# A change to a kernel

A Trainium2 kernel in raw Bass. Each change is traced through the code before it is run; then its result is given, and at the end why.

## The inputs

From the reference program:

~~~python
kernel_name = 'mk_seq_preln_d4_jaxref_r8_49b393'
~~~

The reference program's inputs, by name, type and shape:

~~~text
L0_attn_x: float32 [2, 512, 256]
L0_attn_Wq: float32 [256, 2048]
L0_attn_bq: float32 [2048]
L0_attn_Wk: float32 [256, 2048]
L0_attn_bk: float32 [2048]
L0_attn_Wv: float32 [256, 2048]
L0_attn_bv: float32 [2048]
L0_attn_Wo: float32 [2048, 256]
L0_attn_bo: float32 [256]
L0_ffn_router: float32 [256, 8]
L0_ffn_w_up_gate: float32 [8, 256, 352]
L0_ffn_w_down: float32 [8, 176, 256]
L0_ffn_shared_w_up_gate: float32 [256, 1408]
L0_ffn_shared_w_down: float32 [704, 256]
L1_attn_ln1_w: float32 [256]
L1_attn_ln1_b: float32 [256]
L1_attn_ln2_w: float32 [256]
L1_attn_ln2_b: float32 [256]
L1_attn_time_decay: float32 [256]
L1_attn_time_first: float32 [256]
L1_attn_tmk: float32 [256]
L1_attn_tmv: float32 [256]
L1_attn_tmr: float32 [256]
L1_attn_Wk: float32 [256, 256]
L1_attn_Wv: float32 [256, 256]
L1_attn_Wr: float32 [256, 256]
L1_attn_Wo: float32 [256, 256]
L1_attn_cmk: float32 [256]
L1_attn_cmr: float32 [256]
L1_attn_Wck: float32 [1024, 256]
L1_attn_Wcv: float32 [256, 1024]
L1_attn_Wcr: float32 [256, 256]
L1_ffn_wg: float32 [256, 8]
L1_ffn_fc1_w: float32 [8, 256, 1024]
L1_ffn_fc1_b: float32 [8, 1024]
L1_ffn_fc2_w: float32 [8, 1024, 256]
L1_ffn_fc2_b: float32 [8, 256]
L2_attn_norm_w: float32 [256]
L2_attn_in_proj_w: float32 [1024, 256]
L2_attn_conv_w: float32 [512, 1, 4]
L2_attn_conv_b: float32 [512]
L2_attn_x_proj_w: float32 [33, 512]
L2_attn_dt_w: float32 [512, 1]
L2_attn_dt_b: float32 [512]
L2_attn_A_log: float32 [512, 16]
L2_attn_D_param: float32 [512]
L2_attn_out_proj_w: float32 [256, 512]
L2_ffn_w_gate_up: float32 [2048, 256]
L2_ffn_w_proj: float32 [256, 1024]
L3_attn_wq: float32 [256, 256]
L3_attn_wk: float32 [256, 64]
L3_attn_wv: float32 [256, 64]
L3_attn_wo: float32 [256, 256]
L3_ffn_Wr: float32 [16, 256]
L3_ffn_bias: float32 [16]
L3_ffn_Wg: float32 [16, 256, 128]
L3_ffn_Wu: float32 [16, 256, 128]
L3_ffn_Wd: float32 [16, 128, 256]
L3_ffn_sWg: float32 [256, 128]
L3_ffn_sWu: float32 [256, 128]
L3_ffn_sWd: float32 [128, 256]
~~~

## The kernel

This version passes the check below. Parts that the changes do not touch are left out, as marked.

~~~python
from contextlib import ExitStack
import concourse.bass as bass
from concourse import mybir
import numpy as np
F32 = mybir.dt.float32
F32R = mybir.dt.float32r
BF16 = mybir.dt.bfloat16
U32 = mybir.dt.uint32
ALU = mybir.AluOpType
ACT = mybir.ActivationFunctionType
AX = mybir.AxisListType
P = 128
BATCH, SEQ, DM = 2, 512, 256
TOK = BATCH * SEQ
TT = TOK // P
KT = DM // P
# ... lines 17 to 19 left out
HEADS0, DH0 = 16, 128
# ... lines 21 to 29 left out
        self.eng, self.sem, self.n = eng, sem, 0
    def step(self, ins):
        ins.then_inc(self.sem, 1)
        self.n = self.n + 1
    def sync(self):
        self.eng.wait_ge(self.sem, self.n)
def build(nc, t, out):
    ctx = ExitStack()
    with ctx:
        def sb(name, shape, dt=F32):
            return fixed.take(name, shape, dt)
        def sem(name):
            return ctx.enter_context(nc.semaphore(name))
        psum = ctx.enter_context(nc.psum_tensor("psum", [P, 8, 512], F32))
        bank = [psum[:, i, :] for i in range(8)]
        class Region:
            def __init__(self, start, size):
                self.start, self.at, self.end = start, start, start + size
            def take(self, name, shape, dt=F32):
                here = self.at
                self.at += (int(np.prod(shape[1:])) * mybir.dt.size(dt) + 31) // 32 * 32
                assert self.at <= self.end, (name, self.at - self.start)
                return nc.alloc_sbuf_tensor_at(name, shape, dt, offset=here)
            def fresh(self):
                return Region(self.start, self.end - self.start)
        base = (nc.sbuf_base + 63) // 64 * 64
        fixed = Region(base, 31 * 1024)
        w_even = Region(fixed.end, 26 * 1024)
        w_odd = Region(w_even.end, 52 * 1024 + 128)
        work = Region(w_odd.end, nc.sbuf_usable_end - w_odd.end)
        def early(n, least):
            return isinstance(n, int) and n < least
# ... lines 62 to 65 left out
        ones_col = sb("ones_col", [P, 1])
# ... lines 67 to 72 left out
        before = sb("before", [P, P], BF16)
        ones_bf = sb("ones_bf", [P, P], BF16)
# ... lines 75 to 80 stand in the diff
        meanvar = sb("meanvar", [P, TT, 2])
# ... lines 82 to 86 left out
        s_const = sem("built_by_pool")
# ... lines 88 to 93 left out
        s_norm = sem("ln_tile_normalised")
        s_turn = sem("ln_feature_tile_turned")
        s_xT0 = sem("ln_feature_tile0_ready")
        s_xT1 = sem("ln_feature_tile1_ready")
        s_out = sem("output_stored")
        w, we = work.fresh(), w_even.fresh()
# ... lines 100 to 105 stand in the diff
        CAUSAL = ST * (ST + 1) // 2 * P
        T_AT = {3: 0, 2: 512, 0: 896, 1: 1024}
# ... lines 108 to 113 stand in the diff
        RT = SEQ // HEADS0
        qo = w.take("qo", [DH0, HEADS0, TOK])
        q_by_column = qo[:].rearrange("p h (b l c) -> p b h l c", b=BATCH, l=RT, c=HEADS0)
        s_wq0 = [sem(f"a0_q_or_f1_fc1_weights_loaded{u}") for u in range(2)]
        s_wkv0 = [sem(f"a0_kv_or_f1_fc2_weights_loaded{u}") for u in range(2)]
        s_q_all = sem("a0_all_q_stored")
        s_wo0 = sem("a0_out_weights_loaded")
        s_q_mm, s_k_mm, s_v_mm = sem("a0_q_product"), sem("a0_k_product"), sem("a0_v_product")
        s_q, s_k, s_v = sem("a0_q_ready"), sem("a0_k_ready"), sem("a0_v_ready")
        s_sc = sem("a0_scores_product")
        s_nmax = sem("a0_max_ready")
# ... lines 125 to 132 left out
        s_res = sem("residual_added")
        ADDED = {"a0": 4, "f0": 8, "m1": 12, "f1": 16, "m2": 20, "f2": 24, "a3": 28, "f3": 32}
# ... lines 135 to 138 left out
                        sem("choice_ready"), sem("positions_product"), sem("weights_of_tokens_ready")]
# ... lines 140 to 146 stand in the diff
        s_wb = [sem(f"f0_rows_or_f3_shares_loaded{u}") for u in range(2)] + [sem("f3_shares_loaded2")]
# ... lines 148 to 177 left out
        def slotted(g, w, capacity):
# ... lines 179 to 181 left out
            g.out_rows = nc.dram_tensor(f"{g.name}_out_rows", (g.slots, DM), F32, kind="Internal").ap()
# ... lines 183 to 189 left out
        ffn0 = Layer()
        ffn0.name, ffn0.routed, ffn0.bank, ffn0.count_bank = "f0", 8, 3, 2
# ... lines 192 to 198 left out
        CAP0 = int(np.ceil(TOK * 2 / 8 * 1.25))
        TILES0 = [(c, min(P, CAP0 - c)) for c in range(0, CAP0, P)]
        w, wo_ = work.fresh(), w_odd.fresh()
# ... lines 202 to 213 stand in the diff
        hid0 = [w.take(f"f0_routed_hidden{u}", [P, 2, CAP0]) for u in range(2)]
        here = w.at
        rows0 = [w.take(f"f0_rows_in{u}", [P, len(TILES0), DM]) for u in range(4)]
        slots0 = [w.take(f"f0_slots{u}", [P, KT, CAP0]) for u in range(2)]
# ... lines 218 to 224 stand in the diff
        ffn0.steps += [(c, b, None) for c in range(3, CHUNKS0) for b in range(BATCH)]
        ffn0.piece = [e for e, _, _ in ffn0.steps]
        ffn0.pieces = list(range(CHUNKS0))
        ffn0.rows = [P] * (CHUNKS0 - 1) + [SHARED0 % P]
        ffn0.free = [None, None] + [max(s for s, e in enumerate(ffn0.piece) if e == c - 2) for c in range(2, CHUNKS0)]
# ... lines 230 to 240 left out
        def col_b(name, k):
            return cols_b[:, ROWS_B[name][0] + k:ROWS_B[name][0] + k + 1]
        decay = sb("decay", [P, KT])
        s_rows_b = sem("rows_b_or_f1_fc2_b_loaded")
        we, w = w_even.fresh(), work.fresh()
# ... lines 246 to 253 left out
        here = w.at
        xb = w.take("m1_normalised", [P, TT, DM])
        w.at = here
# ... lines 257 to 259 left out
        here = w.at
# ... lines 261 to 263 left out
        w.at = here
        ck, cr = (w.take(f"m1_c{c}", [P, KT, TOK]) for c in "kr")
        relu = [w.take(f"m1_relu{i}", [P, SEQ]) for i in range(4)]
        here = w.at
        kk, vv, sr = (w.take(f"m1_{c}", [P, KT, TOK]) for c in ("k", "v", "r"))
        bb = w.take("m1_den", [P, BATCH, SEQ + 1])
        w.at = here
# ... lines 271 to 305 left out
        ex.name, ex.routed, ex.bank, ex.count_bank = "f1", EXPERTS1, 7, 7
# ... lines 307 to 310 left out
        w, wo_ = work.fresh(), w_odd.fresh()
# ... lines 312 to 323 left out
        ROWS_OF = ((0, 1), (1, 2), (2, 4), (4, 8))
# ... lines 325 to 332 left out
        gthr = w.take("f2_group_threshold", [P, CHUNK6 // GROUP])
        gthr_neg = w.take("f2_group_threshold_neg", [P, CHUNK6 // GROUP])
        s_abs = sem("f2_rounded_ready")
        s_tern = sem("f2_ternary_ready")
        s_fc1, FC1_0 = s_wq0, 16 * (HEADS0 // 2)
        s_fc2, FC2_0 = s_wkv0, 32 * (HEADS0 // 2)
        CH2 = 2 * DM
        CT2 = CH2 // P
        STATE, TAPS = 16, 4
        w6 = w_odd.fresh()
        we, w = w_even.fresh(), work.fresh()
        in_raw = we.take("m2_in_raw", [P, 2 * CT2, DM])
        out_raw = we.take("m2_out_raw", [P, KT, CH2])
# ... lines 346 to 351 left out
        we = w_even.fresh()
# ... lines 353 to 359 left out
        dt_raw = w6.take("m2_dt_raw", [P, TOK])
        duB = w6.take("m2_b_inputT", [P, 2, TT, 2 * P])
        assert w6.at <= w6_t.start
        u2 = w.take("m2_u", [P, CT2, TOK])
        dt2 = w.take("m2_dt", [P, 2, TOK])
        du2 = w.take("m2_dtu", [P, 2, TOK])
        sz2 = w.take("m2_silu_z", [P, 2, TOK])
        xi2 = [w.take(f"m2_in{i}", [P, BATCH, TAPS - 1 + SEQ]) for i in range(2)]
        A2 = w.take("m2_A", [P, 2 * STATE + 1, 2])
        A_exp = w.take("m2_A_exp", [P, CT2, STATE])
        here = w.at
        xb2 = w.take("m2_normalised", [P, TT, DM])
        w.at = here
        tmp2 = [w.take(f"m2_tmp{i}", [P, 2, TOK]) for i in range(3)]
        w.at = here
# ... lines 375 to 391 left out
        s_bc = sem("m2_bc_steps")
        s_sp_arg = sem("m2_softplus_argument")
        s_sp_fn = sem("m2_softplus_function")
        s_dt = sem("m2_dt_ready")
        s_du, DU_0 = s_h0, 2 * ffn0.routed
# ... lines 397 to 399 left out
        s_cw = [sem(f"m2_c_spread{v}") for v in range(2)]
# ... lines 401 to 406 stand in the diff
        s_hc = sem("m2_state_c_ready")
        s_y_mm = sem("m2_state_summed")
        s_z_mm = sem("m2_z_product")
        s_sz = sem("m2_silu_z_ready")
        s_y5 = sem("m2_y_ready")
# ... lines 412 to 458 left out
        we = w_even.fresh()
# ... lines 460 to 510 left out
        ffn3 = Layer()
        EXPERTS3, HID3 = 16, 128
        w, wo_ = work.fresh(), w_odd.fresh()
        ffn3.gu = wo_.take("f3_gate_up", [P, KT, EXPERTS3 + 1, 2 * HID3])
        ffn3.dn = wo_.take("f3_down", [P, EXPERTS3 // 2 + 1, 2, DM])
        ffn3.s_w, ffn3.loads = s_wload, ffn0.loads + 15
        ffn3.x = [w.take(f"f3_x_{c}", [P, KT, TOK], F32R) for c in ("high", "low")]
        ffn3.w = [[w.take(f"f3_w_{c}{u}", [P, KT, 2 * HID3], F32R) for u in range(2)] for c in ("high", "low")]
# ... lines 519 to 525 stand in the diff
        ffn3.steps += [(e, b, b * EXPERTS3 + e) for b in range(BATCH) for e in range(EXPERTS3)]
        ffn3.pieces = [e for e, _, _ in ffn3.steps]
        ffn3.piece = list(range(len(ffn3.steps)))
        ffn3.rows = [P] * (EXPERTS3 + 1)
        ffn3.free = [None, None] + list(range(len(ffn3.steps) - 2))
        ffn3.name, ffn3.routed, ffn3.bank = "f3", EXPERTS3, 3
# ... lines 532 to 550 left out
        def _(sp):
# ... lines 552 to 555 left out
            sp.dma_start(rows_a[FC1B:FC1B + 64, :], t["L1_ffn_fc1_b"].rearrange("e (r c) -> (e r) c", c=P)).then_inc(s_rows, 16)
# ... lines 557 to 578 stand in the diff
                for u in range(2):
# ... lines 580 to 744 left out
        def _(pool):
# ... lines 746 to 808 left out
            def spread_and_states():
                pool.wait_ge(s_norm, TT * 8)
                pool.tensor_tensor(x[:], x[:], xn[:], ALU.add).then_inc(s_sum, 1)
                def state(N, v, i):
                    for c in range(2):
# ... lines 814 to 816 left out
                        if not early(N, 1):
                            pool.wait_ge(s_y_mm, 2 * N + c - 1)
# ... lines 819 to 830 stand in the diff
                for u in range(STACKS3):
# ... lines 832 to 834 left out
                for c in range(2):
                    for u in range(STACKS3):
                        rows = k_stack3[u][96:128]
                        ins = pool.affine_select(rows, rows.bitcast(F32), pattern=[[-1, REP3], [0, SEQ]], base=-REP3 * c,
                                                 channel_multiplier=1, compare_op=ALU.not_equal, fill=-1.0)
                        if c == 0:
                            ch.step(ins)
                        else:
                            ins.then_inc(s_clear3, 1)
# ... lines 844 to 855 stand in the diff
            ch.sync()
            pool.memset(hid0[1][:, 1, :], 0.0).then_inc(s_const, 1)
# ... lines 858 to 880 left out
        def _(pe):
            def ln_turn(n, src, m=None):
                for b in range(BATCH):
                    for k in range(KT):
                        for j in range(ST):
                            if k == 0:
                                pe.wait_ge(s_norm, TT * n + b * ST + j + 1)
# ... lines 888 to 890 left out
            def keep_busy(c, n):
                for _ in range(n):
                    pe.matmul(bank[c].rearrange("p (a c) -> p a c", a=ST), ident_bf[:], ones_bf[:].unsqueeze(1).broadcast_to([P, ST, P]),
                              start=True, stop=True)
            def busy_until_normalised(n, c, done=None, first=0, per=1):
                for j in range(4):
                    if done is not None:
                        pe.wait_ge(done, first + per * (j + 1))
                    keep_busy(c, 4)
                pe.wait_ge(s_var, BATCH * n + BATCH)
                keep_busy(c, 3)
                pe.wait_ge(s_rstd, BATCH * n + 1)
            pe.wait_ge(s_const, 1)
            pe.wait_ge(s_rows, 16 * 5)
            pe.transpose(bank[7][:, 0:112], rows_a[:], ident[0:112, 0:112]).then_inc(s_cols_mm, 1)
# ... lines 906 to 918 stand in the diff
                        s0 = b * SEQ + j * P
                        mm = pe.matmul(bank[2][:, j * P:(j + 1) * P], xnT[:, k, s0:s0 + P], wkv0[u][:, 1, k, :],
# ... lines 921 to 956 left out
            pe.wait_ge(s_xT0, 2)
# ... lines 958 to 970 stand in the diff
                queries(i)
            pe.wait_ge(s_q_all, 2 * HEADS0)
            kv(0, 0, 0, 0)
            def heads(i, last=False):
                for u in range(2):
                    for b in range(BATCH):
                        n = 4 * i + 2 * u + b
                        scores(n)
                        if not (last and u == 1 and b == 1):
                            nu, nb = (2 * u + b + 1) // 2, (b + 1) % 2
                            kv(n + 1, i + nu // 2, nu % 2, nb)
                        if not early(n, 1):
                            attend(n - 1, 1 - b)
                        turn_prob(n)
            heads(0)
            with pe.Fori(1, HEADS0 // 2 - 1) as i:
                heads(i)
            heads(HEADS0 // 2 - 1, last=True)
            attend(HEADS0 * BATCH - 1, 1)
            pe.wait_ge(s_wo0, 16)
            pe.wait_ge(s_o, HEADS0 * BATCH)
            for j in range(TT):
                o = bank[j // 2][:, (j % 2) * DM:(j % 2 + 1) * DM]
                pe.matmul(o, ones_row[:], bo_row[:], start=True, stop=False)
                for h in range(HEADS0):
                    mm = pe.matmul(o, qo[:, h, j * P:(j + 1) * P], wo0[:, h, :], start=False, stop=(h == HEADS0 - 1))
                if j % 2:
                    mm.then_inc(s_wo_mm, 1)
            def open_sums(c):
                pe.matmul(bank[c], ones_bf[0:1, :], zero_row[:], start=True, stop=True)
            def route(g, n):
                pe.wait_ge(s_xT0, 2 * n + 2)
                pe.wait_ge(s_xT1, 2 * n + 2)
# ... lines 1004 to 1229 left out
            def state_space2():
                pe.wait_ge(s_res, ADDED["f1"])
                pe.wait_ge(s_w1, LOADED["m2"])
                turn_weights(turns2)
                for c in range(CT2):
# ... lines 1235 to 1241 stand in the diff
                pe.wait_ge(s_xpT, 3)
# ... lines 1243 to 1258 left out
                for b in range(BATCH):
                    pe.wait_ge(s_bc, b + 1)
                    pe.matmul(bank[2 + b], dt_row[:], bcd[:, b * SEQ:(b + 1) * SEQ], start=True, stop=True).then_inc(s_ssm_mm, 1)
                for j in range(TT):
                    mm = pe.transpose(bank[0][:, j * 2 * STATE:(j + 1) * 2 * STATE], bcd[0:2 * STATE, j * P:(j + 1) * P],
                                      ident[0:2 * STATE, 0:2 * STATE])
# ... lines 1265 to 1272 stand in the diff
                def turn_back(half, n, c):
                    N = STATE * half + n
# ... lines 1275 to 1281 stand in the diff
                        for j in range(b * ST, (b + 1) * ST):
# ... lines 1283 to 1285 left out
                def add_state(half, n, c):
                    pe.wait_ge(s_hc, 2 * (STATE * half + n) + c + 1)
# ... lines 1288 to 1291 left out
                for half in range(2):
# ... lines 1293 to 1302 stand in the diff
                        if n:
                            add_state(half, n - 1, 1)
                        if n + 1 < STATE:
# ... lines 1306 to 1308 left out
                    pe.wait_ge(s_scan, 2 * STATE * (half + 1))
# ... lines 1310 to 1321 left out
                pe.wait_ge(s_y5, 4)
                out_product((0, 1), False)
                pe.wait_ge(s_y5, 7)
                out_product((2,), False)
                pe.wait_ge(s_y5, 8)
                out_product((3,), True)
# ... lines 1328 to 1338 stand in the diff
                    open_sums(c)
# ... lines 1340 to 1543 left out
        def _(act):
            def ln_copy(m):
                for b in range(BATCH):
# ... lines 1547 to 1553 stand in the diff
                        act.wait_ge(s_v_mm, n + 1)
                        act.copy(v0[:, b], bank[2][:].rearrange("p (j d) -> p j d", j=ST)).then_inc(s_v, 1)
                        for r, j in enumerate((3, 2, 0, 1)):
                            if j != 0:
                                act.wait_ge(s_nmax, 3 * n + min(r, 2) + 1)
                            act.activation(prob[:, T_AT[j]:T_AT[j] + (j + 1) * P],
                                           bank[3 + T_AT[j] // 512][:, T_AT[j] % 512:T_AT[j] % 512 + (j + 1) * P],
# ... lines 1561 to 1566 stand in the diff
                e = g.pieces[n]
                c = 2 * g.rows[e]
                act.copy(g.w[0][n % 2][:, :, 0:c], g.gu[:, :, e, 0:c]).then_inc(s_wh, 1)
            def wide_silu(g, s):
                act.wait_ge(s_wgu, g.step0 + s + 1)
                if s >= 2:
                    act.wait_ge(s_wh_mul, g.step0 + s - 1)
                r = g.rows[g.steps[s][0]]
                act.activation(g.silu[s % 2][0:r, :], bank[4 + 2 * (s % 2)][r % P:r % P + r], ACT.Silu).then_inc(s_wsilu, 1)
            def split_high(g, m, done):
                for b in range(BATCH):
                    o = slice(b * SEQ, (b + 1) * SEQ)
                    act.wait_ge(s_turn, KT * BATCH * m + KT * b + 1)
                    act.copy(xnT[:, 0, o], bank[2 * b]).then_inc(s_xT0, 1)
                    act.copy(g.x[0][:, 0, o], bank[2 * b]).then_inc(s_xhi, 1)
                    act.wait_ge(s_xT1, done + b + 1)
                    act.copy(g.x[0][:, 1, o], xnT[:, 1, o]).then_inc(s_xhi, 1)
# ... lines 1584 to 1662 left out
            def experts1():
# ... lines 1664 to 1669 left out
                def gelu(e):
                    if e >= 2:
                        act.wait_ge(s_eo_mm, SLOTS_1 + e - 1)
                    for c in range(4):
                        act.wait_ge(s_fc1_mm, FC1_1 + 4 * e + c + 1)
                        for m in range(2):
                            at = FC1B + MT * e + 2 * c + m
                            ins = act.activation(hid1[e % 2][:, 2 * c + m, :], bank[5 + c % 2][:, m * CAP1:(m + 1) * CAP1], ACT.Gelu,
                                                 bias=cols_a[:, at:at + 1])
# ... lines 1679 to 1684 left out
            def state_space2():
# ... lines 1686 to 1688 left out
                for b in range(BATCH):
                    act.wait_ge(s_turn, KT * BATCH * 5 + KT * b + 1)
                    act.mul(xnT[:, 0, b * SEQ:(b + 1) * SEQ], bank[2 * b], col_b("L2_attn_norm_w", 0)).then_inc(s_xT0, 1)
                act.wait_ge(s_xpT, 2)
                for c in range(CT2 + 1):
                    if c < CT2:
# ... lines 1695 to 1697 left out
                        act.copy(xi2[c % 2][:, :, TAPS - 1:], psum[:, 4 + 2 * (c % 2):6 + 2 * (c % 2), :]).then_inc(s_in, 1)
                        act.wait_ge(s_in, 2 * c + 1)
                        act.mul(u2[:, c].rearrange("p (b s) -> p b s", b=BATCH), xi2[c % 2][:, :, 0:SEQ], conv_w[:, c, 0:1]).then_inc(s_in, 1)
                    if c > 0:
                        act.wait_ge(s_conv, c)
                        act.activation(u2[:, c - 1], u2[:, c - 1], ACT.Silu, bias=col_b("L2_attn_conv_b", c - 1)).then_inc(s_u, 1)
                def decay_of(half, n, c):
                    N = STATE * half + n
# ... lines 1706 to 1712 stand in the diff
                    N = STATE * half + n
# ... lines 1714 to 1719 left out
                    for j in range(b * ST, min((b + 1) * ST, SCALED)):
                        ins = act.mul(duB[:, n % 2, j, :], duT[:, j, :], bc_cols[:, j, n:n + 1])
                    ins.then_inc(s_duB, 1)
# ... lines 1723 to 1727 left out
                for half in range(2):
                    act.wait_ge(s_sp_arg, 1)
                    for c in range(2):
# ... lines 1731 to 1750 stand in the diff
                    act.wait_ge(s_bc, BATCH + 1)
# ... lines 1752 to 1754 left out
                    for n in range(STATE):
                        if n:
                            decay_of(half, n, 0)
                        if n + 1 < STATE:
                            scale_input(half, n + 1, 1)
                        if n:
# ... lines 1761 to 1768 stand in the diff
                for n, (dst, bank_, scale) in enumerate(QK3):
                    act.wait_ge(s_qk3_mm, n + 1)
                    act.activation(dst[0], bank[bank_][0:dst[0].shape[0]], ACT.Copy, scale=scale).then_inc(s_high3, 1)
                def exponent(n, i):
                    t_, heads = JOBS3[i]
# ... lines 1774 to 1779 left out
                for n in range(UNITS3 + 2):
                    if 2 <= n:
# ... lines 1782 to 1784 left out
                        act.copy(pvT3[:], bank[6]).then_inc(s_pvT3, 1)
# ... lines 1786 to 1834 left out
        def _(dve):
# ... lines 1836 to 1894 left out
            def heads(i, last=False):
                for u in range(2):
                    for b in range(BATCH):
                        n = 4 * i + 2 * u + b
                        for r, j in enumerate((3, 2, 0, 1)):
                            if j != 0:
                                dve.wait_ge(s_sc, 3 * n + min(r, 2) + 1)
                            o = bank[3 + T_AT[j] // 512][:, T_AT[j] % 512:T_AT[j] % 512 + (j + 1) * P]
                            ins = dve.tensor_reduce(nmax[:, j:j + 1], o, AX.X, ALU.max, negate=True)
                            if j != 2:
                                ins.then_inc(s_nmax, 1)
                        if not (last and u == 1 and b == 1):
                            keys(2 * i + (2 * u + b + 1) // 2, n + 1, (b + 1) % 2)
                        dve.wait_ge(s_exp, 4 * n + 4)
                        dve.reciprocal(rinv[:], rsum[:]).then_inc(s_inv, 1)
                        dve.wait_ge(s_inv, n + 1)
                        for r, j in enumerate((3, 2, 0, 1)):
                            o = prob[:, T_AT[j]:T_AT[j] + (j + 1) * P]
                            ins = dve.tensor_scalar(o, o, rinv[:, j:j + 1], None, ALU.mult)
                        ins.then_inc(s_prob, 1)
                        if not early(n, 1):
                            output(2 * i + (2 * u + b + 1) // 2 - 1, n - 1, 1 - b)
                        dve.wait_ge(s_pT_mm, 3 * n + 3)
                        dve.tensor_copy(probT[:, 512:1024], bank[7][:])
                        dve.tensor_copy(probT[:, 1024:1280], bank[5][:, 256:]).then_inc(s_pT1, 1)
# ... lines 1920 to 2251 left out
            def state_space2():
# ... lines 2253 to 2270 left out
                for c in range(CT2):
                    o = u2[:, c].rearrange("p (b s) -> p b s", b=BATCH)
                    dve.wait_ge(s_in, 2 * c + 2)
                    for j in range(1, TAPS):
                        if j > 1:
                            ch.sync()
                        ins = dve.scalar_tensor_tensor(o, xi2[c % 2][:, :, j:j + SEQ], conv_w[:, c, j:j + 1], o, ALU.mult, ALU.add)
# ... lines 2278 to 2285 left out
                def state(half, n):
# ... lines 2287 to 2289 left out
                    for c in range(2):
                        dve.wait_ge(s_B_mm, 2 * N + c + 1)
                        dve.wait_ge(s_dec, 2 * N + c + 1)
                        if N:
                            dve.wait_ge(s_hc, 2 * N + c - 1)
                        for b in range(BATCH):
                            ins = dve.tensor_tensor_scan(h2[c][:, b], dec2[c][:, b], bank[4 + 2 * c + b], 0.0, ALU.mult, ALU.add)
                        ins.then_inc(s_scan, 1)
                def skip_sums(half):
                    for c in range(2):
                        o = u2[:, 2 * half + c].rearrange("p (b s) -> p b s", b=BATCH)
                        dve.wait_ge(s_y_mm, 2 * STATE * (half + 1) - 1 + c)
                        dve.scalar_tensor_tensor(o, o, col_b("L2_attn_D_param", 2 * half + c), psum[:, 2 * c:2 * c + 2, :],
                                                 ALU.mult, ALU.add).then_inc(s_y5, 1)
                for half in range(2):
                    t1, t2, t3 = tmp2
                    if half == 0:
                        for b in range(BATCH):
                            dve.wait_ge(s_ssm_mm, BATCH + b + 1)
                            ins = dve.tensor_copy(dt_raw[:, b * SEQ:(b + 1) * SEQ], bank[2 + b])
                            if b == 0:
                                ch.step(ins)
# ... lines 2312 to 2347 stand in the diff
                    dve.wait_ge(s_duT, DUT_0 + 4 * half + 4)
                    for j in range(ST, TT):
                        ins = dve.tensor_scalar(duB[:, 0, j, :], duT[:, j, :], bc_cols[:, j, 0:1], None, ALU.mult)
# ... lines 2351 to 2360 stand in the diff
                for c in range(4):
                    o = x[:, 2 * c:2 * c + 2, :]
                    dve.wait_ge(s_o5_mm, c + 1)
                    dve.tensor_tensor(o, o, bank[4 + c].rearrange("p (j d) -> p j d", j=2), ALU.add).then_inc(s_res, 1)
            state_space2()
            def ternary2():
                layernorm(8, x, xn, s_res, ADDED["f1"] + 1)
                for b in range(BATCH):
                    for k in range(KT):
                        dve.wait_ge(s_xhi, 4 + 2 * b + k + 1)
                        o = slice(b * SEQ, (b + 1) * SEQ)
                        dve.tensor_tensor(x_lo[:, k, o], bank[2 * b + k], x_hi[:, k, o].bitcast(F32), ALU.subtract).then_inc(s_xlo, 1)
                for n in range(BATCH * MT):
# ... lines 2374 to 2380 left out
                    dve.tensor_tensor(h_lo[i][:], h6[i][:], h_hi[i][:].bitcast(F32), ALU.subtract).then_inc(s_hlo, 1)
# ... lines 2382 to 2386 left out
                for j in range(TT):
                    ins = dve.scalar_tensor_tensor(x[:, j, :], bank[j // 2][:, (j % 2) * DM:(j % 2 + 1) * DM], inv6[:, j:j + 1],
# ... lines 2389 to 2514 left out
~~~

## The check

Each version is built for the chip and then run in the instruction-level simulator with its race detector on. The run must end, and the outputs must be finite and agree with the reference within bounds. A version can fail by a data race, a semaphore race, a deadlock, NaN or inf, wrong values, a read of memory that it has not written, or a refusal by the build. The simulator fills memory that was never written with NaN and refuses most reads of bytes that still belong to an earlier tile.

## Change 1, to the kernel above

~~~diff
--- before.py
+++ after.py
@@ -75,6 +75,7 @@
         zero_row = sb("zero_row", [1, 512], BF16)
         expert_no = sb("expert_no", [P, 16])
         x = sb("x", [P, TT, DM])
+        x_low0 = Region(fixed.at, KT * TOK * 4).take("a0_x_low", [P, KT, TOK], F32R)
         xn = sb("xn", [P, TT, DM])
         xnT = sb("xnT", [P, KT, TOK])
         stats = sb("stats", [P, TT, 6])
@@ -100,6 +101,8 @@
         wq0 = [we.take(f"wq0_{u}", [P, KT, DH0]) for u in range(2)]
         wkv0 = [we.take(f"wkv0_{u}", [P, 2, KT, DH0]) for u in range(2)]
         wo0 = we.take("wo0", [DH0, HEADS0, DM])
+        w_high0, w_low0 = ([we.take(f"a0_w_{c}{u}", [P, KT, DH0], F32R) for u in range(2)] for c in ("high", "low"))
+        SPLIT_Q0 = KT + HEADS0 - 2
         qT = w.take("qT", [DH0, SEQ])
         kT = w.take("kT", [DH0, SEQ])
         v0 = w.take("v0", [P, BATCH, ST, DH0])
@@ -108,6 +111,7 @@
         S_AT = {0: 0, 1: 512, 3: 896, 2: 1024}
         prob = w.take("prob", [P, CAUSAL])
         probT = w.take("probT", [P, CAUSAL])
+        wq_next0 = [prob[:, u * KT * DH0:(u + 1) * KT * DH0].rearrange("p (k d) -> p k d", k=KT) for u in range(2)]
         nmax = w.take("nmax", [P, ST])
         rsum = w.take("rsum", [P, ST])
         rinv = w.take("rinv", [P, ST])
@@ -140,7 +144,7 @@
         s_xhi = sem("x_high_ready")
         s_xlo = sem("x_low_ready")
         s_wload = sem("wide_weights_loaded")
-        s_wh, s_wl = sem("wide_weights_high_ready"), sem("wide_weights_low_ready")
+        s_wh, s_wl = sem("a0_or_wide_weights_high_ready"), sem("a0_or_wide_weights_low_ready")
         s_wgu, s_wsilu = sem("wide_gate_up_product"), sem("wide_silu_ready")
         s_wh_mul, s_wdown = sem("wide_hidden_ready"), sem("wide_down_product")
         WB = 3
@@ -202,12 +206,15 @@
         ffn0.gu = wo_.take("f0_shared_gate_up", [P, KT, CHUNKS0, 2 * P])
         ffn0.dn = wo_.take("f0_shared_down", [P, CHUNKS0 // 2, 2, DM])
         gu0 = wo_.take("f0_gate_up", [P, KT, ffn0.routed, PACK0])
-        eo0 = [wo_.take(f"f0_out{u}", [P, len(TILES0), DM]) for u in range(2)]
         ffn0.x = [w.take(f"f0_x_{c}", [P, KT, TOK], F32R) for c in ("high", "low")]
         ffn0.w = [[w.take(f"f0_w_{c}{u}", [P, KT, 2 * P], F32R) for u in range(2)] for c in ("high", "low")]
         ffn0.silu = [w.take(f"f0_silu{u}", [P, SEQ]) for u in range(2)]
         ffn0.h = [w.take(f"f0_h{u}", [P, SEQ]) for u in range(2)]
         routing(ffn0, w, wo_, 1)
+        here = wo_.at
+        eo0 = [wo_.take(f"f0_out{u}", [P, len(TILES0), DM]) for u in range(2)]
+        x_high0 = Region(here + DM * 4, KT * TOK * 4).take("a0_x_high", [P, KT, TOK], F32R)
+        assert here + DM * 4 + KT * TOK * 4 <= w_odd.end
         slotted(ffn0, w, CAP0)
         dn0 = [w.take("f0_down", [P, ffn0.routed, DM]), w.take("f0_down_tail", [P, ffn0.routed, DM])]
         gate0 = [w.take(f"f0_routed_silu{u}", [P, 2, CAP0]) for u in range(2)]
@@ -218,7 +225,7 @@
         w.at = here
         ffn0.taken = w.take("f0_taken", [P, 2, TT, DM])
         ffn0.s_w, ffn0.loads = s_wload, 8
-        ffn0.high0, ffn0.step0 = 0, 0
+        ffn0.high0, ffn0.step0 = SPLIT_Q0 + HEADS0, 0
         ffn0.put0, ffn0.kept0, ffn0.taken0 = 0, 0, 0
         ffn0.kept_all = 2 * 16 * ffn0.routed // 2
         ffn0.steps = [(0, 0, None), (1, 0, None), (0, 1, None), (1, 1, None), (2, 0, None), (2, 1, None)]
@@ -401,6 +408,8 @@
         s_dec = sem("m2_decay_ready")
         s_duB = sem("m2_b_input_scaled")
         SCALED = TT - 1
+        EXPONENT, LOGARITHM = ((2, 4), (8, 10)), (5, 13)
+        PLUS_ONE, POSITIVE = ((2, 4), (5, 6)), (3, 7)
         def scaled(half, n, b):
             return 2 * (STATE * half + n) + b + 1 - half - (n > 0)
         s_scan = sem("m2_state_ready")
@@ -519,7 +528,7 @@
         ffn3.silu = [w.take(f"f3_silu{u}", [P, SEQ]) for u in range(2)]
         ffn3.h = [w.take(f"f3_h{u}", [P, SEQ]) for u in range(2)]
         ffn3.share = [w.take(f"f3_share{u}", [P, SEQ]) for u in range(WB)]
-        ffn3.high0 = len(ffn0.pieces)
+        ffn3.high0 = ffn0.high0 + len(ffn0.pieces)
         ffn3.step0 = len(ffn0.steps)
         ffn3.share0 = [ROWS_1, ROWS_1, 0]
         ffn3.steps = [(EXPERTS3, b, None) for b in range(BATCH)]
@@ -557,22 +566,27 @@
             sp.dma_start(bo_row[:], t["L0_attn_bo"].rearrange("(a c) -> a c", a=1)).then_inc(s_rows, 16)
             def load_q(i, u):
                 src = t["L0_attn_Wq"].rearrange("(k p) n -> p k n", p=P)[:, :, bass.ds((2 * i + u) * DH0, DH0)]
-                sp.dma_start(wq0[u][:], src).then_inc(s_wq0[u], 16)
+                dst = wq_next0[u] if early(i, 2) and i else wq0[u][:]
+                sp.dma_start(dst, src).then_inc(s_wq0[u], 16)
             def load_kv(i, u):
                 for n, name in enumerate(("L0_attn_Wk", "L0_attn_Wv")):
                     src = t[name].rearrange("(k p) n -> p k n", p=P)[:, :, bass.ds((2 * i + u) * DH0, DH0)]
                     sp.dma_start(wkv0[u][:, n], src).then_inc(s_wkv0[u], 16)
-            for u in range(2):
-                load_q(0, u)
+            for i in range(2):
+                for u in range(2):
+                    load_q(i, u)
             for u in range(2):
                 load_kv(0, u)
             sp.wait_ge(s_const, 1)
             for g in (ffn0, ex):
                 sp.dma_start(g.slot_rows.rearrange("(p s) d -> p s d", p=P), eo0[0][:, 0:1, :].broadcast_to([P, g.slots // P, DM])
                              ).then_inc(s_cleared, 16)
-            with sp.Fori(1, HEADS0 // 2) as i:
+            for u in range(2):
+                sp.wait_ge(s_q_mm, 2 * u + 2)
+                load_q(2, u)
+            with sp.Fori(3, HEADS0 // 2) as i:
                 for u in range(2):
-                    sp.wait_ge(s_q_mm, 4 * i + 2 * u - 2)
+                    sp.wait_ge(s_wl, 2 * i + u - 1)
                     load_q(i, u)
             sp.dma_start(wo0[:], t["L0_attn_Wo"].rearrange("(h p) d -> p h d", p=DH0)).then_inc(s_wo0, 16)
             with sp.Fori(1, HEADS0 // 2) as i:
@@ -819,12 +833,12 @@
                         pool.tensor_tensor(hc2[c][:], h2[c][:], c_wide[v][:].rearrange("p (b s) -> p b s", b=BATCH), ALU.mult
                                            ).then_inc(s_hc, 1)
                 for half in range(2):
+                    pool.wait_ge(s_sp_arg, POSITIVE[half])
+                    pool.wait_ge(s_sp_fn, LOGARITHM[half])
+                    pool.tensor_tensor(dt2[:, 0], tmp2[1][:, 0], tmp2[2][:, 0], ALU.add).then_inc(s_const, 1)
+                    pool.wait_ge(s_const, 3 + 2 * half)
+                    pool.tensor_tensor(du2[:, 0], dt2[:, 0], u2[:, 2 * half], ALU.mult).then_inc(s_const, 1)
                     states(pool, half, state)
-                    if half == 0:
-                        pool.wait_ge(s_y5, 2)
-                        for c in range(2):
-                            pool.wait_ge(s_sz, 2 + c + 1)
-                            pool.tensor_tensor(u2[:, c], u2[:, c], sz2[:, c], ALU.mult).then_inc(s_y5, 1)
             def clear_stacks():
                 pool.wait_ge(s_o5_mm, 4)
                 pool.wait_ge(s_norm, TT * 9)
@@ -844,12 +858,26 @@
                     ch.sync()
                 pool.wait_ge(s_clear3, STACKS3)
             def clear_v():
-                pool.wait_ge(s_res, ADDED["f2"])
+                pool.wait_ge(s_xT1, 10)
                 ch.step(pool.memset(v_all3[:], 0.0))
                 ch.sync()
                 pool.memset(v_all3[:, :, :, DH3:DH3 + 1], 1.0).then_inc(s_clear3, 1)
             pool.wait_ge(s_const, 1)
             ln_rstd(0)
+            for k in range(KT):
+                pool.wait_ge(s_wh, k + 1)
+                pool.tensor_tensor(x_low0[:, k, :], xnT[:, k, :], x_high0[:, k, :].bitcast(F32), ALU.subtract).then_inc(s_wl, 1)
+            for u in range(2):
+                pool.wait_ge(s_wh, KT + u + 1)
+                pool.tensor_tensor(w_low0[u][:], wq_next0[u], w_high0[u][:].bitcast(F32), ALU.subtract).then_inc(s_wl, 1)
+            with pool.Fori(2, HEADS0 // 2) as i:
+                for u in range(2):
+                    pool.wait_ge(s_wh, 2 * i + u + 1)
+                    pool.tensor_tensor(w_low0[u][:], wq0[u][:], w_high0[u][:].bitcast(F32), ALU.subtract).then_inc(s_wl, 1)
+            with pool.Fori(0, HEADS0 // 2) as i:
+                for u in range(2):
+                    pool.wait_ge(s_wh, SPLIT_Q0 + 2 * i + u + 1)
+                    pool.tensor_tensor(w_low0[u][:], wkv0[u][:, 0], w_high0[u][:].bitcast(F32), ALU.subtract).then_inc(s_wl, 1)
             pool.wait_ge(s_wo_mm, 4)
             ch.step(pool.memset(dn0[1][:], 0.0))
             ch.step(pool.memset(hid0[0][:, 1, :], 0.0))
@@ -906,13 +934,18 @@
             pe.wait_ge(s_x, 16)
             busy_until_normalised(0, 4)
             ln_turn(0, xn)
+            def split_product(o, u, b):
+                xs = slice(b * SEQ, (b + 1) * SEQ)
+                for k in range(KT):
+                    pe.matmul(o, w_high0[u][:, k, :], x_high0[:, k, xs], start=(k == 0), stop=False)
+                    pe.matmul(o, w_high0[u][:, k, :], x_low0[:, k, xs], start=False, stop=False)
+                    mm = pe.matmul(o, w_low0[u][:, k, :], x_high0[:, k, xs], start=False, stop=(k == KT - 1))
+                return mm
             def kv(n, i, u, b):
                 if b == 0:
                     pe.wait_ge(s_wkv0[u], 32 * i + 32)
-                for k in range(KT):
-                    mm = pe.matmul(bank[1][:], wkv0[u][:, 0, k, :], xnT[:, k, b * SEQ:(b + 1) * SEQ],
-                                   start=(k == 0), stop=(k == KT - 1))
-                mm.then_inc(s_k_mm, 1)
+                    pe.wait_ge(s_wl, SPLIT_Q0 + 2 * i + u + 1)
+                split_product(bank[1][:], u, b).then_inc(s_k_mm, 1)
                 pe.wait_ge(s_v, n)
                 for j in range(ST):
                     for k in range(KT):
@@ -958,13 +991,18 @@
             pe.wait_ge(s_xT1, 2)
             def queries(i):
                 for u in range(2):
-                    pe.wait_ge(s_wq0[u], 16 * i + 16)
+                    if early(i, 1):
+                        pe.wait_ge(s_wq0[u], 16 * i + 16)
+                    else:
+                        pe.wait_ge(s_wl, 2 * i + u + 1)
                     for b in range(BATCH):
-                        if not early(i, 1):
-                            pe.wait_ge(s_q_all, 4 * i)
-                        for k in range(KT):
-                            mm = pe.matmul(bank[2 * u + b][:], wq0[u][:, k, :], xnT[:, k, b * SEQ:(b + 1) * SEQ],
-                                           start=(k == 0), stop=(k == KT - 1))
+                        if early(i, 1):
+                            for k in range(KT):
+                                mm = pe.matmul(bank[2 * u + b][:], wq0[u][:, k, :], xnT[:, k, b * SEQ:(b + 1) * SEQ],
+                                               start=(k == 0), stop=(k == KT - 1))
+                        else:
+                            pe.wait_ge(s_q_all, 4 * i + 2 * u + b - 3)
+                            mm = split_product(bank[2 * u + b][:], u, b)
                         mm.then_inc(s_q_mm, 1)
             queries(0)
             with pe.Fori(1, HEADS0 // 2) as i:
@@ -1235,7 +1273,6 @@
                     mm = pe.transpose(bank[7][:, c * 64:c * 64 + 33], xp_raw[:, c * P:(c + 1) * P], ident[0:33, 0:33])
                 mm.then_inc(s_cols_mm, 1)
                 pe.wait_ge(s_wt, len(turns1) + len(turns2))
-                busy_until_normalised(7, 6, s_norm, 6 * TT, 2)
                 ln_turn(7, xb2)
                 pe.wait_ge(s_xT0, 8)
                 pe.wait_ge(s_xT1, 8)
@@ -1265,8 +1302,12 @@
                 mm.then_inc(s_cols_mm, 1)
                 for c in range(2):
                     project(CT2 + 2 + c, 4 + 2 * c, s_z_mm)
+                keep_busy(1, 14)
                 def turn_input(half, c):
-                    pe.wait_ge(s_du, DU_0 + 3 * half + c + 1)
+                    if c == 0:
+                        pe.wait_ge(s_const, 4 + 2 * half)
+                    else:
+                        pe.wait_ge(s_du, DU_0 + 2 * half + 1)
                     for j in range(TT):
                         mm = pe.transpose(bank[4 + 2 * c + j // 4][:, j % 4 * P:(j % 4 + 1) * P], du2[:, c, j * P:(j + 1) * P], ident[:])
                     mm.then_inc(s_du_mm, 1)
@@ -1275,7 +1316,7 @@
                     if n:
                         pe.wait_ge(s_scan, 2 * N + c - 1)
                     elif c == 0:
-                        pe.wait_ge(s_du, DU_0 + 3 * half + 3)
+                        pe.wait_ge(s_du, DU_0 + 2 * half + 2)
                     for b in range(BATCH):
                         if n or b == 0:
                             pe.wait_ge(s_duB, scaled(half, n, b))
@@ -1293,10 +1334,13 @@
                     for c in range(2):
                         pe.wait_ge(s_sz, 2 * half + c + 1)
                         turn_input(half, c)
+                    if half:
+                        pe.wait_ge(s_y5, 2)
+                    pe.wait_ge(s_bc, BATCH + 1)
+                    for c in range(4):
+                        open_sums(c)
                     for c in range(2):
                         turn_back(half, 0, c)
-                    for c in range(4):
-                        open_sums(c)
                     for n in range(STATE):
                         if n + 1 < STATE:
                             turn_back(half, n + 1, 0)
@@ -1328,11 +1372,10 @@
             def ternary2():
                 pe.wait_ge(s_tern, 3)
                 pe.wait_ge(s_y5, 8)
-                pe.wait_ge(s_sz, 6)
+                pe.wait_ge(s_sz, 8)
                 pe.wait_ge(s_res, ADDED["m2"])
                 turn_weights(turns6)
                 pe.wait_ge(s_wt, len(turns1) + len(turns2) + len(turns6))
-                busy_until_normalised(8, 6)
                 ln_turn(8, xn)
                 pe.wait_ge(s_xlo, 8)
                 for c in range(4):
@@ -1547,7 +1590,32 @@
                     act.wait_ge(s_turn, KT * BATCH * m + KT * b + 1)
                     act.copy(xnT[:, 0, b * SEQ:(b + 1) * SEQ], bank[2 * b][:]).then_inc(s_xT0, 1)
             ln_copy(0)
-            with act.Fori(0, HEADS0 // 2) as i:
+            def split_query(i, u):
+                act.wait_ge(s_wq0[u], 16 * i + 16)
+                if early(i, 2):
+                    act.copy(w_high0[u][:], wq_next0[u]).then_inc(s_wh, 1)
+                else:
+                    act.wait_ge(s_q_mm, 4 * i + 2 * u - 2)
+                    act.copy(w_high0[u][:], wq0[u][:]).then_inc(s_wh, 1)
+            def split_key(i, u):
+                act.wait_ge(s_wkv0[u], 32 * i + 32)
+                if early(i, 1):
+                    act.wait_ge(s_q_mm, 2 * HEADS0 - 2 + 2 * u)
+                else:
+                    act.wait_ge(s_k_mm, 4 * i + 2 * u - 2)
+                act.copy(w_high0[u][:], wkv0[u][:, 0]).then_inc(s_wh, 1)
+            act.wait_ge(s_xT0, 2)
+            act.wait_ge(s_xT1, 2)
+            for k in range(KT):
+                act.copy(x_high0[:, k, :], xnT[:, k, :]).then_inc(s_wh, 1)
+            for u in range(2):
+                split_query(1, u)
+            with act.Fori(2, HEADS0 // 2) as i:
+                for u in range(2):
+                    split_query(i, u)
+            for u in range(2):
+                split_key(0, u)
+            def heads(i, last=False):
                 for u in range(2):
                     for b in range(BATCH):
                         n = 4 * i + 2 * u + b
@@ -1561,6 +1629,11 @@
                                            ACT.Exp, bias=nmax[:, j:j + 1], accum_out=rsum[:, j:j + 1]).then_inc(s_exp, 1)
                         act.wait_ge(s_pT_mm, 3 * n + 1)
                         act.copy(probT[:, 0:512], bank[0][:]).then_inc(s_pT0, 1)
+                    if not last:
+                        split_key(i + 1, u)
+            with act.Fori(0, HEADS0 // 2 - 1) as i:
+                heads(i)
+            heads(HEADS0 // 2 - 1, last=True)
             def wide_high(g, n):
                 if g.free[n] is not None:
                     act.wait_ge(s_wgu, g.step0 + g.free[n] + 1)
@@ -1706,7 +1779,10 @@
                     if n:
                         act.wait_ge(s_scan, 2 * N + c - 1)
                     else:
-                        act.wait_ge(s_dt, 2 * half + c + 1)
+                        if c == 0:
+                            act.wait_ge(s_const, 3 + 2 * half)
+                        else:
+                            act.wait_ge(s_dt, half + 1)
                     act.activation(dec2[c][:].rearrange("p b s -> p (b s)"), dt2[:, c], ACT.Exp,
                                    scale=A2[:, N, c:c + 1]).then_inc(s_dec, 1)
                 def scale_input(half, n, b):
@@ -1731,20 +1807,23 @@
                         m = 2 * half + c
                         act.activation(du2[:, c], dt_raw[:], ACT.Abs, scale=col_b("L2_attn_dt_w", m), bias=col_b("L2_attn_dt_b", m)
                                        ).then_inc(s_sp_fn, 1)
-                        act.wait_ge(s_sp_fn, 6 * half + 2 * c + 1)
+                        act.wait_ge(s_sp_fn, EXPONENT[half][c] - 1)
                         act.activation(du2[:, c], du2[:, c], ACT.Exp, scale=-1.0).then_inc(s_sp_fn, 1)
+                    if half:
+                        act.wait_ge(s_dec, 2 * STATE)
+                        for c in range(2):
+                            m = 2 * half + c
+                            act.activation(dt2[:, c], dt_raw[:], ACT.Identity, scale=col_b("L2_attn_dt_w", m), bias=col_b("L2_attn_dt_b", m)
+                                           ).then_inc(s_sp_fn, 1)
                     for c in range(2):
-                        act.wait_ge(s_sp_arg, 1 + 2 * half + c + 1)
+                        act.wait_ge(s_sp_arg, PLUS_ONE[half][c])
                         if half:
                             act.wait_ge(s_hc, 2 * STATE - 1 + c)
                         act.activation(tmp2[1][:, c], tmp2[0][:, c], ACT.Ln).then_inc(s_sp_fn, 1)
                     for c in range(2):
                         act.wait_ge(s_z_mm, 2 * half + c + 1)
                         z = psum[:, 4 + 2 * c:6 + 2 * c, :]
-                        if half:
-                            act.activation(sz2[:, c].rearrange("p (b s) -> p b s", b=BATCH), z, ACT.Silu).then_inc(s_sz, 1)
-                        else:
-                            act.copy(xi2[c][:, :, 0:SEQ], z).then_inc(s_sz, 1)
+                        act.copy(sz2[:, c].rearrange("p (b s) -> p b s", b=BATCH) if half else xi2[c][:, :, 0:SEQ], z).then_inc(s_sz, 1)
                     copy_input(half, 0)
                     decay_of(half, 0, 0)
                     copy_input(half, 1)
@@ -1761,8 +1840,10 @@
                             decay_of(half, n, 1)
                         if n + 2 < STATE:
                             scale_input(half, n + 2, 0)
+                act.wait_ge(s_sz, 4)
                 for c in range(2):
-                    act.wait_ge(s_sz, c + 1)
+                    act.activation(sz2[:, c], sz2[:, c], ACT.Silu).then_inc(s_sz, 1)
+                for c in range(2):
                     act.activation(xi2[c][:, :, 0:SEQ], xi2[c][:, :, 0:SEQ], ACT.Silu).then_inc(s_sz, 1)
             def attention3():
                 ln_copy(7)
@@ -2312,36 +2393,43 @@
                         ins.then_inc(s_sp_arg, 1)
                         dve.wait_ge(s_sp_arg, 1)
                         ch.sync()
-                    for c in range(2):
-                        m = 2 * half + c
-                        ch.step(dve.tensor_scalar(dt2[:, c], dt_raw[:], col_b("L2_attn_dt_w", m), col_b("L2_attn_dt_b", m), ALU.mult, ALU.add))
                     if half == 0:
+                        for c in range(2):
+                            ch.step(dve.tensor_scalar(dt2[:, c], dt_raw[:], col_b("L2_attn_dt_w", c), col_b("L2_attn_dt_b", c), ALU.mult, ALU.add))
                         dve.wait_ge(s_cols_mm, 4)
                         dve.tensor_copy(bc_cols[:], bank[0][:, 0:TT * 2 * STATE].rearrange("p (j n) -> p j n", j=TT)).then_inc(s_bc, 1)
-                    def rest_of(c):
-                        dve.wait_ge(s_sp_fn, 6 * half + 2 * c + 2)
+                    def plus_one(c):
+                        dve.wait_ge(s_sp_fn, EXPONENT[half][c])
                         if half:
                             dve.wait_ge(s_scan, 2 * STATE - 1 + c)
-                        dve.tensor_scalar(t1[:, c], du2[:, c], 1.0, None, ALU.add).then_inc(s_sp_arg, 1)
-                        dve.wait_ge(s_sp_arg, 1 + 2 * half + c + 1)
+                            ins = dve.scalar_tensor_tensor(t1[:, c], du2[:, c], 1.0, ones_col[:].broadcast_to([P, TOK]), ALU.add, ALU.mult)
+                        else:
+                            ins = dve.tensor_scalar(t1[:, c], du2[:, c], 1.0, None, ALU.add)
+                        ins.then_inc(s_sp_arg, 1)
+                    def rounded_off(c):
+                        dve.wait_ge(s_sp_arg, PLUS_ONE[half][c])
                         if half:
                             dve.wait_ge(s_y_mm, 2 * STATE - 1 + c)
                         ch.step(dve.scalar_tensor_tensor(t3[:, c], t1[:, c], -1.0, du2[:, c], ALU.add, ALU.subtract))
                     def positive_part(c):
                         ch.sync()
-                        ch.step(dve.scalar_tensor_tensor(t3[:, c], dt2[:, c], 0.0, t3[:, c], ALU.max, ALU.subtract))
-                    def times_u(c):
-                        ch.sync()
-                        dve.wait_ge(s_sp_fn, 6 * half + 4 + c + 1)
-                        dve.tensor_tensor(dt2[:, c], t2[:, c], t3[:, c], ALU.add).then_inc(s_dt, 1)
-                        dve.wait_ge(s_dt, 2 * half + c + 1)
-                        dve.tensor_tensor(du2[:, c], dt2[:, c], u2[:, 2 * half + c], ALU.mult).then_inc(s_du, 1)
-                    rest_of(0)
-                    positive_part(0)
-                    rest_of(1)
-                    times_u(0)
-                    positive_part(1)
-                    times_u(1)
+                        if half:
+                            dve.wait_ge(s_sp_fn, 10 + c + 1)
+                        return dve.scalar_tensor_tensor(t3[:, c], dt2[:, c], 0.0, t3[:, c], ALU.max, ALU.subtract)
+                    plus_one(0)
+                    if half:
+                        plus_one(1)
+                    rounded_off(0)
+                    positive_part(0).then_inc(s_sp_arg, 1)
+                    if half == 0:
+                        plus_one(1)
+                    rounded_off(1)
+                    ch.step(positive_part(1))
+                    ch.sync()
+                    dve.wait_ge(s_sp_fn, LOGARITHM[half] + 1)
+                    dve.tensor_tensor(dt2[:, 1], t2[:, 1], t3[:, 1], ALU.add).then_inc(s_dt, 1)
+                    dve.wait_ge(s_dt, half + 1)
+                    dve.tensor_tensor(du2[:, 1], dt2[:, 1], u2[:, 2 * half + 1], ALU.mult).then_inc(s_du, 1)
                     if half:
                         skip_sums(0)
                     dve.wait_ge(s_bc, BATCH + 1)
@@ -2351,10 +2439,13 @@
                     ins.then_inc(s_du, 1)
                     for n in range(STATE):
                         state(half, n)
+                for c in range(2):
+                    dve.wait_ge(s_sz, 4 + c + 1)
+                    dve.tensor_tensor(u2[:, c], u2[:, c], sz2[:, c], ALU.mult).then_inc(s_y5, 1)
                 skip_sums(1)
                 dve.wait_ge(s_y5, 6)
                 for c in range(2):
-                    dve.wait_ge(s_sz, 4 + c + 1)
+                    dve.wait_ge(s_sz, 6 + c + 1)
                     o = u2[:, 2 + c].rearrange("p (b s) -> p b s", b=BATCH)
                     dve.tensor_tensor(o, o, xi2[c][:, :, 0:SEQ], ALU.mult).then_inc(s_y5, 1)
                 dve.wait_ge(s_sum, 2)
~~~

### Trace

1. Hunks in order.
 - x_low0: an F32R alias at fixed.at, over xn's 8 KiB (KT*TOK*4 = 8192 bytes; xn is TT*DM*4 = 8192).
 - w_high0, w_low0: 4 × KT*DH0*4 = 4 KiB in w_even. SPLIT_Q0 = 2+16-2 = 16.
 - wq_next0: two views of prob, columns 0..511.
 - eo0 moves after routing; x_high0 lies in w_odd from eo0's second row.
 - ffn0.high0 = 32; ffn3.high0 follows.
 - EXPONENT, LOGARITHM, PLUS_ONE, POSITIVE constants.
 - SP: new query loads. Pool: the c=0 softplus tail, the low halves, clear_v's wait. PE: split products, m2 order. ACT: splits, Silu moved. DVE: softplus order, the final multiplies.

2. Space in w_even, 26 KiB = 26624 bytes. wq0: 2×1024 = 2048. wkv0: 2×2048 = 4096. wo0: 16×256×4 = 16384. These sum to 22528; the new 4096 gives 26624. `assert self.at <= self.end` holds with equality, provided nothing else is taken from this `we`; the lines around are left out only at 88-93, before `w, we = work.fresh(), w_even.fresh()`, and hunk context shows the takes starting at once. The sum closes exactly.

3. prob: CAUSAL = 10*128 = 1280 columns; wq_next0 uses 0..511. Legal.

4. x_low0 overwrites xn. `Region(fixed.at,...)` is made before xn is taken, and stats comes after xn, so the alias is exactly xn. Does PE still read xn? ln_turn(0, xn) transposes it. Pool writes x_low0[:,k] after `pool.wait_ge(s_wh, k + 1)`, and ACT raises that after `act.wait_ge(s_xT0, 2)` and `act.wait_ge(s_xT1, 2)`. Those increments follow copies of both feature tiles of both batches, hence all transposes. Closed. The next xn writer is the second layernorm, after the residual of a0, which follows all k products. Closed.

5. x_high0 in w_odd, from eo0[0]'s second tile. SP's clear reads `eo0[0][:, 0:1, :]`, the first DM*4 bytes only; x_high0 starts at here + DM*4. eo0[1] and later tiles are written in f0. Do loads of f0 weights into w_odd touch it? gu, dn, gu0 and what routing takes from `wo_` lie below `here`. eo0[0][:,0:1] is zeroed by an unseen line under s_const. Closed on the printed lines; an `assert` covers the top.

6. SP order. load_q(0,u) to wq0; load_q(1,u) to prob via `early(i, 2) and i`. Then `sp.wait_ge(s_q_mm, 2 * u + 2)` and load_q(2,u): wq0[u] was read by queries(0) for u, whose counts are 1,2 for u=0 and 3,4 for u=1. Right. Loop i≥3: wait s_wl ≥ 2i+u-1. s_wl counts: 2 from x, then pair i=1 gives 3,4, pair i=2 gives 5,6; in general, (i,u) completes at 2+2(i-1)+u+1 = 2i+u+1. Load (3,u) waits 5+u: pair (2,u) done, which is both high and low reads of wq0[u]. Right. Both loads of one s_wq0[u] in flight: load 0 and load 1 share the semaphore.

7. Is that a semaphore race? load_q(0,u) and load_q(1,u) both raise s_wq0[u], with no wait between; PE waits `pe.wait_ge(s_wq0[u], 16 * i + 16)` = 16 at i=0. The Trainium skill says two DMAs in flight that share one semaphore can fill each other's count, so 16 can be met by a mix of the two DMAs' engine completions. In the old code load (1,u) came after s_q_mm ≥ 2+2u, after the wait at 16. Does anything in the new code hold load 1 behind the wait? SP issues four loads in a row with no wait between.

8. Could a different line close it? The two loads stand on the same queue, yet completion is not FIFO per issuing engine; even with equal k = 16, each engine's increments come in ring order but engines progress apart, so engine 0 may have done both while engine 5 did none. The wait at 16 can then pass with part of wq0 not landed. Before it, queries(0) has only waits on s_xT0/s_xT1, which concern x. Passing code does have comparable pairs: load_kv puts two DMAs on s_wkv0[u], but waits for 32·i+32, the sum of both, so no mix matters there; rows likewise wait the total 16*5. The load (2,u) raises to 48 after s_q_mm ≥ 2u+2; ACT's `act.wait_ge(s_wq0[u], 16 * i + 16)` at i=1 needs 32, while load (2,u) may be in flight by then.

9. The i=1 wait at ACT: load (2,u) needs s_q_mm ≥ 2u+2, which follows PE's wait at 16, not at 32. So load 1 and load 2 may also overlap, and 32 can be met by increments of load 2. A second case of the same shape. From i=3 the load waits s_wl, which follows ACT's wait for the previous load: ordered.

10. Low halves. w_high0[u] rewritten for (i,u) after `act.wait_ge(s_q_mm, 4 * i + 2 * u - 2)`: for i=2, u=0 that is 6, the count after queries(1), u=0 (4+2). Right. w_low0 follows s_wh at 2+2(i-1)+u+1 = 2i+u+1, matching Pool's wait. split_key(0,u) waits 30+2u: queries(7) u gives 28+2u+2. Right. Keys: SPLIT_Q0+2i+u+1 = 17 for the first; s_wl after queries is 2+14 = 16. Right.

11. Key loop: act split_key(i+1,u) waits s_k_mm ≥ 4(i+1)+2u-2 = 4i+2u+2, the products of (i,u); PE issues those ahead. wkv0 reload waits sit in unshown SP lines (the loop `sp.Fori(1, HEADS0 // 2)` after wo0); whether they cover Pool's and ACT's reads of wkv0[u][:,0] rests on a v product which follows `pe.wait_ge(s_wl, ...)`, so a wait on s_v_mm would order them.

12. prob: ACT's first exponent write follows its own copy of wq_next0, but Pool reads it too; the scores follow kv(0), which waits s_wl ≥ 17, past Pool's reads. Closed.

13. queries: `s_q_all` ≥ 4i+2u+b-3: at i=1,u=0,b=0 it is 1, the first bank evacuated. Right.

14. m2 counts, half 0: ACT fn: Abs 1, Exp 2, Abs 3, Exp 4, Ln 5, 6; half 1: Abs 7, Exp 8, 9, 10, Identity 11, 12, Ln 13, 14. These match EXPONENT and LOGARITHM. sp_arg: 1; plus_one 2; positive 3; plus_one 4; half 1: 5, 6, 7. Match. s_const: 1, 2 (hid0 memset), then 3, 4 and 5, 6; match. DVE raises s_du twice per half. s_sz: 2, 4, then 6 and 8. Match.

15. Weighing: the shared s_wq0 with loads 0 and 1 both in flight is certain in the code, on every schedule, since no wait separates them and the partial wait of 16 is met by increments of either. It is met at the very first query product, before anything else in the change. The race detector is forecast to report a wait that different increments can meet.

Verdict before the run: it fails with a semaphore race (chance of passing: 14 in 100).

### Result

The version failed with a semaphore race.

~~~text
SemaphoreRace: PE (I-1584) waits for semaphore $114 a0_q_or_f1_fc1_weights_loaded0 >= 16, which can be met by SP (I-349) (incremented it to 16) and also by SP (I-351) (incremented it to 32): on hardware the wait may pass after either.
~~~

## Trying a fix

Steps 7 and 8 found this. Semaphore $114 is s_wq0[0]; PE's count of 16 is met by load_q(0, 0), I-349, or by load_q(1, 0), I-351, which brings it to 32. Step 9's overlap of loads 1 and 2 needs the same order: each load after its predecessor's full count.

~~~diff
--- before.py
+++ after.py
@@ -573,9 +573,11 @@
                     src = t[name].rearrange("(k p) n -> p k n", p=P)[:, :, bass.ds((2 * i + u) * DH0, DH0)]
                     sp.dma_start(wkv0[u][:, n], src).then_inc(s_wkv0[u], 16)
-            for i in range(2):
-                for u in range(2):
-                    load_q(i, u)
+            for u in range(2):
+                load_q(0, u)
             for u in range(2):
                 load_kv(0, u)
+            for u in range(2):
+                sp.wait_ge(s_wq0[u], 16)
+                load_q(1, u)
             sp.wait_ge(s_const, 1)
             for g in (ffn0, ex):
@@ -584,4 +586,5 @@
             for u in range(2):
                 sp.wait_ge(s_q_mm, 2 * u + 2)
+                sp.wait_ge(s_wq0[u], 32)
                 load_q(2, u)
             with sp.Fori(3, HEADS0 // 2) as i:
~~~

Load 1 now starts only after load 0's sixteen increments, and load 2 only after thirty-two, so neither can fill an earlier count. From load 3 on, s_wl already follows ACT's wait for the previous load. The new waits depend only on loads SP has already issued, so they cannot deadlock, and every total stays the same. The remaining risk is a second fault in the long split or softplus reordering, hidden by this early stop. Chance of passing: 77 in 100.

The patched version passed the check.

The run confirms that the message is gone with both waits in place; the patched version was not run on a chip. It cures the fault. It gives up having loads 0 and 1 of one `u` in flight together, which a semaphore of its own for load 1 would keep. Moving `load_kv(0, u)` ahead of load 1 is not part of the cure, and no run tested the wait for 32 alone.

## Why change 1 failed

The rule comes from the message and the Trainium skill's DMA page: engines finish independently, so two DMAs in flight can fill one count together. An increment outside a count is safe when it is ordered after the wait, or after the increments that the wait counted. Before the change, `load_q(1, u)` waited on `s_q_mm` for 2 + 2u, which PE reaches after its own wait of 16. A chip could read `wq0` partly stale; not run there.

The trace in hindsight. Steps 7 and 8 decided it, and they hold. Step 2 says that lines are left out only at 88-93, but lines 125-132, 135-138 and others are left out while this `we` still stands. Its sum holds all the same, since the region is exactly full and a further take would have failed the `assert` when the kernel was built. Step 9's second case, ACT's wait for 32 beside `load_q(2, u)`, is real in the failing code but not named by the message; the patched version closes it with `sp.wait_ge(s_wq0[u], 32)`. Step 5 (the line that zeroes eo0), step 11 (the reload waits of `wkv0`), step 12 (where `scores` raises `s_sc`) and step 13 (where `s_q_all` rises) rested on left-out lines. The patched version keeps all of those layouts and waits, so its pass settles them for the simulator only.

To carry over. When a change prefetches a further DMA on a semaphore that already counts an earlier one, check that a wait for the earlier count orders the later issue, or that every wait covers the sum of all DMAs in flight.
